# Attention scores computed as 32-row matmuls read straight from the K rows, with the P1 and P2 unit schedule re-cut

A Trainium2 kernel in raw Bass, reviewed for correctness before it was run.

## The reference

~~~python
import numpy as np
import jax
import jax.numpy as jnp
def _softmax(x, axis=-1):
    return jax.nn.softmax(x, axis=axis)
def _gelu(x):
    return jax.nn.gelu(x, approximate=True)
def _silu(x):
    return jax.nn.silu(x)
def _sigmoid(x):
    return jax.nn.sigmoid(x)
def _layernorm(x, axis=-1, eps=1e-05):
    m = jnp.mean(x, axis=axis, keepdims=True)
    v = jnp.var(x, axis=axis, keepdims=True)
    return (x - m) / jnp.sqrt(v + eps)
def _scatter_add(tgt, idx, src, axis=0):
    return tgt.at[idx].add(src)
def _segment_sum(src, seg, n):
    return jax.ops.segment_sum(src, seg, n)
kernel_name = 'mk_prb_d1_jaxref_r8_cf0fcd'
def setup_inputs(seed: int=0):
    np.random.seed(seed)
    _w = jnp.asarray
    def _L0_attn_setup():
        import jax, jax.numpy as jnp
        import numpy as np
        N_HEAD = 16
        NEG_INF = jnp.finfo(jnp.float32).min
        key = jax.random.key(seed)
        k1, k2, k3, k4 = jax.random.split(key, 4)
        B, T, C = (4, 256, 128)
        x = jax.random.normal(k1, (B, T, C), dtype=jnp.float32)
        w_attn = jax.random.normal(k2, (C, 3 * C), dtype=jnp.float32) * C ** (-0.5)
        w_proj = jax.random.normal(k3, (C, C), dtype=jnp.float32) * C ** (-0.5)
        decay_raw = jax.random.normal(k4, (N_HEAD,), dtype=jnp.float32)
        return {'x': x, 'w_attn': w_attn, 'w_proj': w_proj, 'decay_raw': decay_raw}
    _L0_attn_in = _L0_attn_setup()
    def _L0_ffn_setup():
        import jax, jax.numpy as jnp
        import numpy as np
        B, T, D = (2, 256, 128)
        E, DFF, TOPK = (8, 512, 2)
        TEMPERATURE = 1.0
        key = jax.random.key(seed)
        k_x, k_w1, k_w2, k_r = jax.random.split(key, 4)
        x = jax.random.normal(k_x, (B, T, D), dtype=jnp.float32)
        W1 = jax.random.normal(k_w1, (E, DFF, D), dtype=jnp.float32) * 0.02
        W2 = jax.random.normal(k_w2, (E, D, DFF), dtype=jnp.float32) * 0.02
        Wr = jax.random.normal(k_r, (E, D), dtype=jnp.float32) * 0.02
        return {'x': x, 'W1': W1, 'W2': W2, 'Wr': Wr}
    _L0_ffn_in = _L0_ffn_setup()
    _d = {'L0_attn_x': _L0_attn_in['x'], 'L0_attn_w_attn': _L0_attn_in['w_attn'], 'L0_attn_w_proj': _L0_attn_in['w_proj'], 'L0_attn_decay_raw': _L0_attn_in['decay_raw'], 'L0_ffn_W1': _L0_ffn_in['W1'], 'L0_ffn_W2': _L0_ffn_in['W2'], 'L0_ffn_Wr': _L0_ffn_in['Wr']}
    _x0 = _d['L0_attn_x']
    _d['L0_attn_x'] = jax.random.normal(jax.random.fold_in(jax.random.key(seed), 1), (8, 512, 128), dtype=_x0.dtype)
    del _x0
    return _d
def reference(L0_attn_x, L0_attn_w_attn, L0_attn_w_proj, L0_attn_decay_raw, L0_ffn_W1, L0_ffn_W2, L0_ffn_Wr):
    def _L0_attn_ref(x, w_attn, w_proj, decay_raw):
        import jax, jax.numpy as jnp
        import numpy as np
        N_HEAD = 16
        NEG_INF = jnp.finfo(jnp.float32).min
        B, T, C = x.shape
        H = N_HEAD
        D = C // H
        qkv = x @ w_attn
        q, k, v = jnp.split(qkv, 3, axis=-1)
        q = q.reshape(B, T, H, D).transpose(0, 2, 1, 3)
        k = k.reshape(B, T, H, D).transpose(0, 2, 1, 3)
        v = v.reshape(B, T, H, D).transpose(0, 2, 1, 3)
        idx = jnp.arange(T)
        causal = jnp.where(idx[None, :] > idx[:, None], NEG_INF, 0.0).astype(jnp.float32)
        decay = jax.nn.softplus(decay_raw)
        dist = jnp.maximum(idx[:, None] - idx[None, :], 0).astype(jnp.float32)
        log1p_dist = jnp.log1p(dist)
        logw = -jnp.log1p(decay[:, None, None] * log1p_dist)
        attn_mask = causal[None, :, :] + logw
        scores = jnp.einsum('bhqd,bhkd->bhqk', q, k) * (1.0 / jnp.sqrt(jnp.float32(D)))
        scores = scores + attn_mask[None]
        att = jax.nn.softmax(scores, axis=-1)
        y = jnp.einsum('bhqk,bhkd->bhqd', att, v)
        y = y.transpose(0, 2, 1, 3).reshape(B, T, C)
        return y @ w_proj
    def _L0_ffn_ref(x, W1, W2, Wr):
        import jax, jax.numpy as jnp
        import numpy as np
        B, T, D = (2, 256, 128)
        E, DFF, TOPK = (8, 512, 2)
        TEMPERATURE = 1.0
        logits = jnp.einsum('btd,ed->bte', x, Wr)
        probs = jax.nn.softmax(logits / TEMPERATURE, axis=-1)
        topk_vals, topk_idx = jax.lax.top_k(probs, TOPK)
        router_weights = topk_vals / topk_vals.sum(-1, keepdims=True)
        one_hot = jax.nn.one_hot(topk_idx, E, dtype=x.dtype)
        gate = jnp.einsum('btk,btke->bte', router_weights, one_hot)
        h = jax.nn.silu(jnp.einsum('btd,efd->btef', x, W1))
        y = jnp.einsum('btef,edf->bted', h, W2)
        out = jnp.einsum('bte,bted->btd', gate, y)
        return out
    x = L0_attn_x
    xn = _layernorm(x, axis=-1)
    x = x + _L0_attn_ref(xn, L0_attn_w_attn, L0_attn_w_proj, L0_attn_decay_raw) + _L0_ffn_ref(xn, L0_ffn_W1, L0_ffn_W2, L0_ffn_Wr)
    return x
_drawn_inputs = setup_inputs
def setup_inputs(seed=0):
    import zlib
    import numpy as np
    out = dict(_drawn_inputs(seed))
    spreads = {}
    factors = {}
    for name, (base, spread) in spreads.items():
        noise = np.random.default_rng([zlib.crc32(name.encode()), seed]).standard_normal(out[name].shape)
        drawn = base * np.exp(spread * noise) if base else spread * noise
        out[name] = jnp.asarray(drawn.astype(out[name].dtype))
    for name, factor in factors.items():
        out[name] = (out[name] * factor).astype(out[name].dtype)
    return out
~~~

## The kernel before

This version passed the check below.

Parts that the change does not touch are left out, as marked.

~~~python
from contextlib import ExitStack
import concourse.bass as bass
from concourse import mybir
F32 = mybir.dt.float32
F32R = mybir.dt.float32r
I32 = mybir.dt.int32
U32 = mybir.dt.uint32
BF16 = mybir.dt.bfloat16
ALU = mybir.AluOpType
ACT = mybir.ActivationFunctionType
AX = mybir.AxisListType
P = 128
BATCH, SEQ, C = 8, 512, 128
HEADS = 16
HD = C // HEADS
QUADS = 4
QROWS = P // QUADS
GROUPS = HEADS // QUADS
NGROUP = BATCH * GROUPS
TILES = SEQ // P
NTILE = BATCH * TILES
EXPERTS, DFF = 8, 512
FT = DFF // P
EPS = 1e-5
SCALE = float(HD) ** -0.5
NEG = -3.0e38
ROW_HI, ROW_LO, ROW_HI2 = 8, 16, 24
P1_UNITS = 10
P2_UNITS = 5
DVE_TILES, DVE_TILES_LAST, LAST_GROUPS = (3, 2), (1, 3, 2), 2
TILE_UNITS = {0: (0, 1), 1: (2, 3), 2: (4,), 3: (2, 3)}
TILE_COLS = {0: slice(0, 512), 1: slice(0, 384), 2: slice(0, 256), 3: slice(384, 512)}
DVE_BATCHES, POOL_BATCHES = (0, 1, 3, 4, 6, 7), (2, 5)
P1_ALL, P2_ALL = P1_UNITS * NGROUP, P2_UNITS * NGROUP
TOPK = 2
SECOND_PICK_SLOT = 3
SLOTS_USED = (BATCH * SEQ * TOPK + EXPERTS * (P - 1)) // P
SLOTS_UNROLL = 12
SLOT_LOOPS = -(-SLOTS_USED // SLOTS_UNROLL)
SLOTS = SLOT_LOOPS * SLOTS_UNROLL
RING = 6
ACT_UNROLL = 24
ROW = C + 2
TOKEN_ROW = 1 + ROW
NOWHERE = 1 << 20
NORM_PARTS = (slice(0, TILES), slice(TILES, NTILE))
PICKS_STEP, GAP_STEP = 12, 13
TWO23 = 8388608.0
LOOP_FIRST, LOOP_SLOTS, LOOP_TIMES = 5, 8, 3
LAST_SLOT = NGROUP + 5
def dve_tiles(at):
    return DVE_TILES_LAST if not at.looped and at.c >= NGROUP - LAST_GROUPS else DVE_TILES
def decay_done(at, tile):
    last_groups = 0 if dve_tiles(at) is DVE_TILES else at.c - (NGROUP - LAST_GROUPS)
    if tile in dve_tiles(at):
        return True, at.groups(len(DVE_TILES), 1 + dve_tiles(at).index(tile) + last_groups)
    return False, at.groups(4, (2, 4)[tile] - 2 * last_groups)
def slot_steps(n):
# ... lines 59 to 86 left out
    per_batch("XT", -3)
    step("P1", n, NGROUP, 6, 8)
    step("P2", n - 2, NGROUP, 3)
    step("MT", n - 1, NGROUP)
    step("PV", n - 3, NGROUP, 3)
    step("P1", n, NGROUP, 8, 10)
    step("NT", n - 4, NGROUP)
    step("P2", n - 2, NGROUP, 4)
    step("SC", n - SECOND_PICK_SLOT - 1, NTILE)
    if n == SECOND_PICK_SLOT:
        steps.append(("SR", 0))
    step("SL", n - SECOND_PICK_SLOT, NTILE)
    step("WL", n - NGROUP, GROUPS)
    return steps
PROLOGUE = [("KA", 0), ("QA", 0), ("K", 0), ("Q", 0)]
MISC_KINDS = ("QA", "KA", "V", "Q", "K", "MT", "NT", "YT", "PJ")
# ... lines 103 to 112 left out
MISC = misc_uses()
MISC_PERIOD = MISC["MT", 8 + 8] - MISC["MT", 8]
class At:
    def __init__(self, i, c):
        if isinstance(i, int):
            self.i, self.c, self.looped = 0, LOOP_SLOTS * i + c, False
        else:
            self.i, self.c, self.looped = i, c, True
    def groups(self, per, more=0):
        k = per * self.c + more
        return self.i * (per * LOOP_SLOTS) + k if self.looped else k
    def batches(self, per, more=0):
        k = per * (self.c // GROUPS) + more
        return self.i * (per * LOOP_SLOTS // GROUPS) + k if self.looped else k
    def misc(self, kind, more=0):
        k = MISC[kind, self.c] + more
        return self.i * MISC_PERIOD + k if self.looped else k
    def misc_before(self, kind, groups, more=0):
        k = MISC[kind, self.c - groups] + more
        return self.i * MISC_PERIOD + k if self.looped else k
    @property
    def g(self):
        return self.c % GROUPS
    def ring(self, size):
        return self.c % size
    @property
    def parity(self):
        return self.c // GROUPS % 2
def run_prologue(steps):
    for kind, d in PROLOGUE:
        if kind in steps:
            steps[kind](At(0, d))
def run_slots(eng, steps):
    def slot(i, c, n):
        for kind, d, *more in slot_steps(n):
# ... lines 148 to 157 left out
def build(nc, x_in, w_attn, w_proj, decay_raw, w1t, w2t, wrt, out):
    with ExitStack() as ctx:
        def sb(name, shape, dt=F32):
            return ctx.enter_context(nc.sbuf_tensor(name, shape, dt))
        def sem(name):
            return ctx.enter_context(nc.semaphore(name))
        xt_dram = nc.dram_tensor("xt_dram", (BATCH - 2, P, SEQ), F32).ap()
        rows_dram = nc.dram_tensor("rows_dram", (SLOTS * P, ROW), F32).ap()
        picked_dram = nc.dram_tensor("picked_dram", (BATCH * SEQ * TOPK, C), F32).ap()
        ps1 = ctx.enter_context(nc.psum_tensor("ps1", [P, 2, 512], F32))
        ps2 = ctx.enter_context(nc.psum_tensor("ps2", [P, 2, 2, 512], F32))
        psO = ctx.enter_context(nc.psum_tensor("psO", [P, 512], F32))
        psM = ctx.enter_context(nc.psum_tensor("psM", [P, 512], F32))
# ... lines 171 to 196 left out
        rstd = sb("rstd", [P, NTILE])
        xt = sb("xt", [P, 2, SEQ])
        values = sb("values", [P, 2, TILES, HEADS, QROWS])
        y = sb("y", [P, 2, TILES, C])
        yt = sb("yt", [P, SEQ])
        q_hi, q_lo, k_hi, k_lo = (sb(name, [P, SEQ], F32R) for name in ("q_hi", "q_lo", "k_hi", "k_lo"))
        q_rows = sb("q_rows", [P, 4, SEQ], F32R)
        k_rows = sb("k_rows", [P, 2, SEQ], F32R)
        k_heads = [sb(f"k_heads{r}", [P, QUADS, SEQ], F32R) for r in range(4)]
        neg_max = sb("neg_max", [P, 2, TILES, QUADS])
        max_cols = sb("max_cols", [P, 2, TILES, QUADS, QROWS])
        probs = sb("probs", [P, 2, P2_UNITS, 1024])
        start_used = [0]
        def early(*shape):
            n = 1
            for k in shape:
                n *= k
            a = start_used[0]
# ... lines 215 to 229 left out
        top1, top2, best, gap_exp, place = (early(NTILE) for _ in range(5))
        xt_early = early(BATCH - 2, SEQ)
        picked = probs[:].rearrange("p a u k -> p (a u k)")[:, 0:NTILE * TOPK * C].rearrange(
            "p (t k c) -> p t k c", k=TOPK, c=C)
        hidden, hidden_t = (probs[:].rearrange("p a u k -> p (a u k)")[:, a:a + 2 * DFF].rearrange(
            "p (r f) -> p r f", f=DFF) for a in (NTILE * TOPK * C, NTILE * TOPK * C + 2 * DFF))
        send_rows = [sb(f"send_rows{r}", [P, TOKEN_ROW]) for r in range(2)]
        slot_rows = [k_heads[0][:].bitcast(F32).rearrange("p q s -> p (q s)")[:, j * ROW:(j + 1) * ROW]
                     for j in range(RING)]
        slot_xt, slot_y8 = (values[:].rearrange("p a t h r -> p (a t h r)")[:, a:a + n * P].rearrange(
            "p (r c) -> p r c", c=P) for a, n in ((0, 2), (2 * P, RING)))
        slot_y = [slot_y8[:, j] for j in range(RING)]
        o_rows = sb("o_rows", [P, 2, SEQ])
        rden = sb("rden", [P, TILES, QUADS])
        rank = sb("rank", [P, EXPERTS])
        gate1 = sb("gate1", [P, NTILE])
# ... lines 246 to 249 left out
        places = sb("places", [P, TOPK, NTILE], I32)
        row_ids = sb("row_ids", [P, TOPK, NTILE], I32)
        expert_at = sb("expert_at", [P, SLOTS], I32)
        consts_dma = sem("consts_dma")
        first_x_loaded = sem("first_x_loaded")
        x_loaded = sem("x_loaded")
        zeroed = sem("zeroed")
        pool_consts = sem("pool_consts")
        w_rows_ready = sem("w_rows_ready")
        decay_ready = sem("decay_ready")
        wdist_log = sem("wdist_log")
        wdist_ready = sem("wdist_ready")
        wdist_causal = sem("wdist_causal")
        stats_ready = sem("stats_ready")
        var_ready = sem("var_ready")
        rstd_ready = sem("rstd_ready")
        xn_ready = sem("xn_ready")
        misc_full = sem("misc_full")
        misc_free = sem("misc_free")
        hi_ready = sem("hi_ready")
        k_loaded = sem("k_loaded")
        p1_full = sem("p1_full")
        p1_free = sem("p1_free")
        max_hi = sem("max_hi")
        max_ready = sem("max_ready")
        p2_full = sem("p2_full")
        exp_ready = sem("exp_ready")
        pool_probs = sem("pool_probs")
        dve_probs = sem("dve_probs")
# ... lines 279 to 317 left out
        def xt_start(b):
            return xt[:, b, :] if b < 2 else xt_early[:, b - 2, :]
        half, w2_rows = EXPERTS * DFF // 2, w2t.rearrange("e (f p) c -> p (e f) c", p=P)
        weight_parts = (
            (w1[:, :half], w1t[:, :half]), (w1[:, half:], w1t[:, half:]),
            (w2[:, :half].rearrange("p (f c) -> p f c", c=C), w2_rows[:, :EXPERTS * FT // 2]),
            (w2[:, half:].rearrange("p (f c) -> p f c", c=C), w2_rows[:, EXPERTS * FT // 2:]))
        def unit_heads(w):
            return range(QUADS) if w == 4 else range(2 * (w % 2), 2 * (w % 2) + 2)
        def apply_decay(eng, at, w, tile):
            heads = unit_heads(w)
            part = probs[:, at.ring(2), w, :].rearrange("p (h k) -> p h k", h=len(heads))[:, :, TILE_COLS[tile]]
            weights = wdist[:, at.g * QUADS + heads[0]:at.g * QUADS + heads[-1] + 1, 0:SEQ - tile * P]
            if tile in DVE_TILES:
                return eng.scalar_tensor_tensor(out=part, in0=part, scalar=1.0, in1=weights, op0=ALU.min,
                                                op1=ALU.mult)
            return eng.tensor_tensor(part, part, weights, ALU.mult)
        def add_picked(engine, eng, batches, summed):
            for n, b in enumerate(batches):
# ... lines 337 to 342 left out
        with nc.Block() as block:
            @block.sync
            def _(sp):
# ... lines 346 to 353 left out
                sp.dma_start(x_all[:, TILES:, :], x_in[1:].rearrange("b (t p) c -> p (b t) c", p=P)
                             ).then_inc(x_loaded, 16)
                sp.wait_ge(slot_table, 2)
                sp.dma_start(rows_dram.rearrange("(s p) c -> p s c", p=P),
                             empty_row[:].rearrange("p (s c) -> p s c", s=1).broadcast_to([P, SLOTS, ROW])
                             ).then_inc(filled, 16)
                sp.wait_ge(zeroed, 4)
                def k_step(at):
                    sp.wait_ge(misc_free, at.misc("K", 1))
                    for quad in range(QUADS):
                        rows = slice(quad * QROWS, (quad + 1) * QROWS)
                        sp.dma_start(k_heads[at.ring(4)][rows, quad, :].bitcast(F32),
                                     k_rows[rows, at.ring(2), :].bitcast(F32)).then_inc(k_loaded, 16)
                def xt_step(at):
                    sp.wait_ge(xt_stored, 16 * (BATCH - 2))
                    sp.wait_ge(misc_free, at.misc_before("K", GROUPS + 1, 1))
                    sp.dma_start(xt[:, at.parity, :],
                                 xt_dram[bass.ds(at.batches(1, -2), 1)].rearrange("b p s -> p (b s)")
                                 ).then_inc(xt_loaded, 16)
                run_prologue({"K": k_step})
                for b in range(2, BATCH):
                    sp.wait_ge(start_xt_ready, b + 1)
                    sp.dma_start(xt_dram[b - 2], xt_early[:, b - 2, :]).then_inc(xt_stored, 16)
                def send_load(at):
                    r = at.ring(2)
                    if at.looped or at.c >= 2:
                        sp.wait_ge(second_sent[r], at.groups(8, -8 * r))
                    sp.wait_ge(rows_ready, 2)
                    sp.dma_start(send_rows[r][:], xn_all[:, bass.ds(at.groups(1), 1), :].rearrange("p a c -> p (a c)")
                                 ).then_inc(send_loaded[r], 16)
                def weights_load(at):
                    last = At(0, NGROUP - GROUPS + at.c)
                    sp.wait_ge(pool_probs, decay_done(last, 0 if 1 in dve_tiles(last) else 1)[1])
                    sp.wait_ge(dve_probs, decay_done(last, 2)[1])
                    sp.dma_start(*weight_parts[at.c]).then_inc(w1_dma if at.c < 2 else w2_dma, 16)
                run_slots(sp, {"K": k_step, "XT": xt_step, "SL": send_load, "WL": weights_load})
                def load_rows(i, j):
                    sp.dma_start(slot_rows[j], rows_dram[bass.ds(i * (RING * P) + j * P, P), :]
                                 ).then_inc(rows_loaded[j], 16)
                sp.wait_ge(rows_sent, 16 * NTILE)
                for sent in second_sent:
                    sp.wait_ge(sent, 8 * NTILE)
                for j in range(RING):
                    load_rows(0, j)
                with sp.Fori(1, SLOTS // RING) as i:
# ... lines 399 to 401 left out
                for j in range(RING):
                    sp.wait_ge(y_sent[j], 16 * (SLOTS // RING))
                for b in range(BATCH):
                    sp.dma_start(picked[:, b * TILES:(b + 1) * TILES].rearrange("p t k c -> p t (k c)"),
# ... lines 406 to 417 left out
            def _(pool):
                nc.gpsimd.memset(ident[:], 1.0).then_inc(pool_consts, 1)
                nc.gpsimd.memset(mask_q[:], 0.0).then_inc(pool_consts, 1)
                nc.gpsimd.memset(mask_k[:], 0.0).then_inc(pool_consts, 1)
                nc.gpsimd.memset(minus_half[:], -0.5).then_inc(pool_consts, 1)
                nc.gpsimd.memset(ones[:], 1.0).then_inc(pool_consts, 1)
                nc.gpsimd.memset(empty_row[:], 0.0).then_inc(slot_table, 1)
                pool.wait_ge(slot_table, 1)
                nc.gpsimd.iota(empty_row[:, 0:1].bitcast(I32), pattern=[[0, 1]], base=NOWHERE, channel_multiplier=1
# ... lines 427 to 435 left out
                nc.gpsimd.iota(dist[:], pattern=[[1, SEQ]], base=0, channel_multiplier=-1,
                               allow_small_or_imprecise_dtypes=True).then_inc(ident_ready, 1)
                nc.gpsimd.iota(rank[:], pattern=[[-1, EXPERTS]], base=EXPERTS, channel_multiplier=0,
                               allow_small_or_imprecise_dtypes=True).then_inc(ident_ready, 1)
                pool.wait_ge(ident_ready, 1)
                nc.gpsimd.tensor_copy(ident_bf[:], ident[:]).then_inc(ident_ready, 1)
                nc.gpsimd.affine_select(out=before[:], in_=ones[:], compare_op=ALU.is_ge, fill=0.0, base=-1,
                                        pattern=[[1, P]], channel_multiplier=-1).then_inc(ident_ready, 1)
                nc.gpsimd.iota(slot_no[:], pattern=[[1, SLOTS]], base=0, channel_multiplier=0,
                               allow_small_or_imprecise_dtypes=True).then_inc(slot_table, 1)
                for k in range(TOPK):
                    nc.gpsimd.iota(row_ids[:, k, :], pattern=[[TOPK * P, NTILE]], base=k, channel_multiplier=TOPK
                                   ).then_inc(slot_table, 1)
                for t in k_heads:
                    nc.gpsimd.memset(t[:].bitcast(F32), 0.0).then_inc(zeroed, 1)
                for n, tiles in enumerate(NORM_PARTS):
                    pool.wait_ge(var_ready, 3 * n + 3)
                    nc.gpsimd.tensor_tensor(rstd[:, tiles], var_eps[:, tiles], minus_half[:, tiles], ALU.pow
                                            ).then_inc(rstd_ready, 1)
                for g in range(GROUPS):
                    pool.wait_ge(wdist_ready, g + 1)
# ... lines 457 to 468 left out
                def p2_step(at, w):
# ... lines 470 to 472 left out
                    if not at.looped and at.c < GROUPS:
                        pool.wait_ge(wdist_causal, at.c + 1)
                    pool.wait_ge(exp_ready, at.groups(P2_UNITS, w + 1))
                    apply_decay(nc.gpsimd, at, w, tile).then_inc(pool_probs, 1)
                def send_step(at):
                    pool.wait_ge(send_loaded[at.ring(2)], at.groups(8, 16 - 8 * at.ring(2)))
                    nc.gpsimd.nop(nofuse=True)
                    send_row(send_rows[at.ring(2)], second_sent[at.ring(2)])
                run_slots(pool, {"P2": p2_step, "SC": send_step})
                def slot(i, j):
# ... lines 483 to 485 left out
                    nc.gpsimd.indirect_dma_start(
                        out=picked_dram, out_offset=bass.IndirectOffsetOnAxis(
                            ap=slot_rows[j % RING][:, 0:1].bitcast(U32), axis=0),
                        in_=slot_y[j % RING], in_offset=None, bounds_check=last_row, oob_is_err=False
                    ).then_inc(y_sent[j % RING], 16)
                last_row = nc.gpsimd.to_reg(BATCH * SEQ * TOPK - 1)
                with pool.Fori(0, SLOT_LOOPS) as i:
# ... lines 493 to 496 left out
            def _(act):
                act.wait_ge(dve_init, 2)
                nc.scalar.activation(dec_exp[:], dec_abs[:], ACT.Exp, scale=-1.0).then_inc(act_init, 1)
                act.wait_ge(act_init, 1)
                nc.scalar.activation(dec_log[:], dec_exp[:], ACT.Ln, bias=1.0).then_inc(act_init, 1)
# ... lines 502 to 509 left out
                def decay_exp(g):
                    w = wdist[:, g * QUADS:(g + 1) * QUADS, :]
                    nc.scalar.activation(w, w, ACT.Exp, scale=-1.0).then_inc(wdist_ready, 1)
                def hi_step(kind, hi):
                    def step(at):
                        act.wait_ge(misc_full, at.misc(kind, 1))
                        nc.scalar.activation(hi[:], psM[:], ACT.Copy).then_inc(hi_ready, 1)
                    return step
                def q_step(at):
                    act.wait_ge(misc_full, at.misc("Q", 1))
                    nc.scalar.activation(q_rows[:, at.ring(4), :], psM[:], ACT.Copy).then_inc(misc_free, 1)
                def k_step(at):
                    act.wait_ge(misc_full, at.misc("K", 1))
                    nc.scalar.activation(k_rows[:, at.ring(2), :], psM[:], ACT.Identity,
                                         bias=one_row_k[:, 0:1]).then_inc(misc_free, 1)
                def v_step(at):
                    act.wait_ge(misc_full, at.misc("V", 1))
                    nc.scalar.activation(values[:, at.parity, :, :, 0:HD],
                                         psM[:].rearrange("p (t h d) -> p t h d", t=TILES, h=HEADS),
                                         ACT.Copy).then_inc(misc_free, 1)
                def p2_step(at, w):
                    act.wait_ge(p2_full, at.groups(P2_UNITS, w + 1))
                    nc.scalar.activation(probs[:, at.ring(2), w, :],
                                         ps2[:, (at.c * P2_UNITS + w) % 2].rearrange("p a b -> p (a b)"),
                                         ACT.Exp).then_inc(exp_ready, 1)
                def pv_step(at, chunk):
                    if chunk == 3:
                        act.wait_ge(pv_full, at.groups(1, 1))
                        nc.scalar.activation(o_rows[:, at.ring(2), :], psO[:], ACT.Copy).then_inc(o_ready, 1)
                def yt_step(at):
                    act.wait_ge(misc_full, at.misc("YT", 1))
                    nc.scalar.activation(yt[:], psM[:], ACT.Copy).then_inc(misc_free, 1)
                parts = {"QA": hi_step("QA", q_hi), "KA": hi_step("KA", k_hi), "Q": q_step, "K": k_step,
                         "V": v_step, "P2": p2_step, "PV": pv_step, "YT": yt_step}
                for b in range(BATCH):
                    act.wait_ge(start_xt_full, b + 1)
                    nc.scalar.activation(xt_start(b), ps1[:, b % 2], ACT.Copy).then_inc(start_xt_ready, 1)
                    if b == 0:
                        act.wait_ge(row_masks, 1)
# ... lines 549 to 553 left out
                act.wait_ge(gates_step, GAP_STEP)
                nc.scalar.activation(gap_exp[:], gap_exp[:], ACT.Exp).then_inc(gap_ready, 1)
                act.wait_ge(xt_stored, 16 * (BATCH - 2))
                act.wait_ge(filled, 16)
                run_slots(act, parts)
                def slot(i, j):
                    s = i * ACT_UNROLL + j
                    act.wait_ge(up_full, s + 1)
                    nc.scalar.activation(hidden[:, j % 2], ps1[:, j % 2], ACT.Silu).then_inc(hidden_ready, 1)
                with act.Fori(0, SLOTS // ACT_UNROLL) as i:
                    for j in range(ACT_UNROLL):
                        slot(i, j)
            @block.vector
            def _(dve):
# ... lines 568 to 614 left out
                def lo_step(number, hi, lo):
                    def step(at):
                        dve.wait_ge(hi_ready, at.batches(2, number))
                        nc.vector.tensor_tensor(lo[:], psM[:], hi[:].bitcast(F32), ALU.subtract).then_inc(misc_free, 1)
                    return step
                all_heads = {"QA": lo_step(2, q_hi, q_lo), "KA": lo_step(1, k_hi, k_lo)}
# ... lines 621 to 697 left out
                v.tensor_copy(expert_at[:], slot_expert[:]).then_inc(slot_table, 1)
                def p1_step(at, u0, u1):
                    for u in range(u0, u1):
                        bank = ps1[:, u % 2]
                        r = at.ring(2)
                        dve.wait_ge(p1_full, at.groups(P1_UNITS, u + 1))
                        pair, v = u // 5, u % 5
                        if v < 2:
                            todo = [(bank[:, 0:512], neg_max[:, r, 3, 2 * pair + v:2 * pair + v + 1])]
                        elif v < 4:
                            q = 2 * pair + v - 2
                            todo = [(bank[:, 0:384], neg_max[:, r, 2, q:q + 1]),
                                    (bank[:, 384:512], neg_max[:, r, 0, q:q + 1])]
                        else:
                            todo = [(bank.rearrange("p (h k) -> p h k", h=2),
                                     neg_max[:, r, 1, 2 * pair:2 * pair + 2])]
                        for src, dst in todo:
                            last = nc.vector.tensor_reduce(dst, src, AX.X, ALU.max, negate=True)
                        last.then_inc(p1_free, 1)
                def send_second(at):
                    dve.wait_ge(rows_sent, 16 * NTILE)
                    set_rows(1, gate2)
                def hl_step(at):
                    dve.wait_ge(p1_free, at.groups(P1_UNITS, P1_UNITS))
                    r = at.ring(2)
                    hi = max_cols[:, r, :, :, 0]
                    nc.vector.tensor_copy(hi.bitcast(F32R), neg_max[:, r]).then_inc(max_hi, 1)
                    dve.wait_ge(max_hi, at.groups(1, 1))
                    nc.vector.tensor_tensor(max_cols[:, r, :, :, 1], neg_max[:, r], hi,
                                            ALU.subtract).then_inc(max_ready, 1)
                def mt_step(at):
                    dve.wait_ge(misc_full, at.misc("MT", 1))
                    q = q_rows[:, at.ring(4), :]
                    nc.vector.tensor_tensor(q, psM[:], q.bitcast(F32), ALU.add).then_inc(misc_free, 1)
                def dw_step(at, tiles):
                    if not at.looped and at.c < GROUPS:
                        dve.wait_ge(wdist_causal, at.c + 1)
                    for tile in dve_tiles(at):
                        if tile in tiles:
                            dve.wait_ge(exp_ready, at.groups(P2_UNITS, TILE_UNITS[tile][-1] + 1))
                            for w in TILE_UNITS[tile]:
                                last = apply_decay(nc.vector, at, w, tile)
                            last.then_inc(dve_probs, 1)
                def nt_step(at):
                    dve.wait_ge(misc_full, at.misc("NT", 1))
                    o = psM[:].rearrange("p (t q r) -> p t q r", t=TILES, q=QUADS)
                    nc.vector.reciprocal(rden[:], o[:, :, :, HD]).then_inc(den_ready, 1)
                    dve.wait_ge(den_ready, at.groups(1, 1))
                    c0 = at.g * QUADS * HD
                    nc.vector.tensor_tensor(
                        y[:, at.parity, :, c0:c0 + QUADS * HD].rearrange("p t (q d) -> p t q d", q=QUADS),
                        o[:, :, :, 0:HD],
                        rden[:].rearrange("p t (q a) -> p t q a", a=1).broadcast_to([P, TILES, QUADS, HD]),
                        ALU.mult).then_inc(misc_free, 1)
                def pj_step(at):
                    dve.wait_ge(misc_full, at.misc("PJ", 1))
                    x = x_all[:, bass.ds(at.batches(TILES), TILES), :]
                    nc.vector.tensor_tensor(x, psM[:].rearrange("p (t c) -> p t c", t=TILES), x,
                                            ALU.add).then_inc(misc_free, 1)
                run_slots(dve, {**all_heads, "P1": p1_step, "HL": hl_step, "MT": mt_step, "DW": dw_step, "SR": send_second, "NT": nt_step,
                                "PJ": pj_step})
                def token_copy(i, j):
                    dve.wait_ge(slot_xt_full, i * SLOTS_UNROLL + j + 1)
                    v.tensor_copy(slot_xt[:, j % 2], psM[:, 0:P]).then_inc(slot_xt_ready, 1)
                def slot(i, j, last=False):
                    s = i * SLOTS_UNROLL + j
                    dve.wait_ge(turned_full, s + 1)
                    v.tensor_copy(hidden_t[:, j % 2], ps2[:, 0, j % 2]).then_inc(turned_ready, 1)
                    if not (last and j >= SLOTS_UNROLL - 2):
                        token_copy(i, j + 2)
# ... lines 768 to 779 left out
            def _(pe):
# ... lines 781 to 783 left out
                def misc_use(at, kind):
                    if MISC[kind, at.c] or at.looped:
                        pe.wait_ge(misc_free, at.misc(kind))
                def transposes(src):
                    for t in range(TILES):
# ... lines 789 to 796 left out
                def all_heads_step(kind, w):
                    def step(at):
                        misc_use(at, kind)
                        if kind == "KA" and (at.looped or at.c >= 2 * GROUPS):
                            pe.wait_ge(xt_loaded, at.batches(16, -16))
                        mm(psM[:], w, xt[:, at.parity, :], start=True, stop=True).then_inc(misc_full, 1)
                    return step
                def v_step(at):
# ... lines 805 to 809 left out
                def rows_step(kind, hi_to, hi, lo_to, lo):
                    def step(at):
                        misc_use(at, kind)
                        mm(psM[:], hi_to[:, at.g, :], hi[:], start=True, stop=False)
                        mm(psM[:], lo_to[:, at.g, :], lo[:], start=False, stop=True).then_inc(misc_full, 1)
                    return step
                def p1_step(at, u0, u1):
                    q = q_rows[:, at.ring(4), :]
                    k = k_heads[at.ring(4)]
                    def scores(dst, tile, quad, first=True):
                        n = (tile + 1) * P
                        mm(dst[:, 0:n], q[:, tile * P:n], k[:, quad, 0:n], start=first, stop=False)
                    def mask(dst, blocks):
                        return mm(dst, ident_bf[:], mask_q[:, 0:blocks * P], start=False, stop=True)
                    if u0 == 0:
                        pe.wait_ge(misc_free, at.misc("Q", 1))
                        pe.wait_ge(k_loaded, at.groups(64, 64))
                    for u in range(u0, u1):
                        if at.looped or at.c * P1_UNITS + u >= 2:
                            pe.wait_ge(p1_free, at.groups(P1_UNITS, u - 1))
                        bank = ps1[:, u % 2]
                        pair, v = u // 5, u % 5
                        if v < 2:
                            scores(bank, 3, 2 * pair + v)
                            last = mask(bank[:, 384:512], 1)
                        elif v < 4:
                            scores(bank[:, 0:384], 2, 2 * pair + v - 2)
                            scores(bank[:, 384:512], 0, 2 * pair + v - 2, first=False)
                            last = mask(bank[:, 256:512], 2)
                        else:
                            scores(bank[:, 0:256], 1, 2 * pair)
                            scores(bank[:, 256:512], 1, 2 * pair + 1, first=False)
                            last = mask(bank.rearrange("p (h k) -> p h k", h=2)[:, :, P:2 * P], 2)
                        last.then_inc(p1_full, 1)
                def mt_step(at):
                    misc_use(at, "MT")
                    pe.wait_ge(max_ready, at.groups(1, 1))
                    transposes(lambda t: max_cols[:, at.ring(2), t].rearrange("p q r -> p (q r)"))
                def p2_step(at, w):
                    q = q_rows[:, at.ring(4), :]
                    k = k_heads[at.ring(4)]
                    if w == 0:
                        pe.wait_ge(misc_free, at.misc("MT", 1))
                    if at.looped or at.c * P2_UNITS + w >= 2:
                        pe.wait_ge(exp_ready, at.groups(P2_UNITS, w - 1))
                    pair = ps2[:, (at.c * P2_UNITS + w) % 2]
                    def scores(dst, tile, quad, first=True):
                        a = tile * P
                        return mm(dst, k[:, quad, a:a + P], q[:, a:], start=first, stop=w == 4)
                    def mask(dst):
                        return mm(dst, ident_bf[:], mask_k[:], start=False, stop=True)
                    masks = []
                    for s, quad in enumerate(unit_heads(w)):
                        if w < 2:
                            scores(pair[:, s, :], 0, quad)
                            masks.append(pair[:, s, 0:P])
                        elif w < 4:
                            scores(pair[:, s, 0:384], 1, quad)
                            scores(pair[:, s, 384:512], 3, quad, first=False)
                            masks.append(pair[:, s, 0:P])
                        else:
                            last = scores(pair[:, s // 2, s % 2 * 256:s % 2 * 256 + 256], 2, quad)
                    for dst in masks:
                        last = mask(dst)
                    last.then_inc(p2_full, 1)
                def pv_step(at, chunk):
                    if chunk == 0 and (at.looped or at.c > 0):
                        pe.wait_ge(o_ready, at.groups(1))
                    tile = (0, 1, 3, 2)[chunk]
                    on_dve, done = decay_done(at, tile)
                    pe.wait_ge(dve_probs if on_dve else pool_probs, done)
                    for quad in range(QUADS):
                        unit, a, n = {0: (quad // 2, quad % 2 * 512, 512), 1: (2 + quad // 2, quad % 2 * 512, 384),
# ... lines 883 to 888 left out
                def nt_step(at):
                    misc_use(at, "NT")
                    pe.wait_ge(o_ready, at.groups(1, 1))
                    transposes(lambda t: o_rows[:, at.ring(2), t * P:(t + 1) * P])
                def yt_step(at):
# ... lines 894 to 920 left out
                mm(psO[:, 0:256], before[:], picks, start=True, stop=True)
                mm(psO[:, 256:512], ones[:], picks, start=True, stop=True).then_inc(counts_full, 1)
                run_slots(pe, parts)
                pe.wait_ge(slot_table, 6)
                pe.wait_ge(misc_free, len(MISC))
                pe.wait_ge(exp_ready, P2_ALL)
                pe.wait_ge(p1_free, P1_ALL)
                def positive(s, less):
                    return not isinstance(s, int) or s - less >= 0
# ... lines 930 to 932 left out
                def turn_tokens(i, j):
                    s = i * SLOTS_UNROLL + j
                    pe.wait_ge(rows_loaded[j % RING], i * (SLOTS_UNROLL // RING * 16) + (j // RING + 1) * 16)
                    if positive(s, 1):
                        pe.wait_ge(slot_xt_ready, s)
                    nc.tensor.transpose(psM[:, 0:P], slot_rows[j % RING][:, 2:], ident[:]).then_inc(slot_xt_full, 1)
                def up(i, j, at):
                    s = i * SLOTS_UNROLL + j
# ... lines 941 to 983 left out
def kernel(L0_attn_x, L0_attn_w_attn, L0_attn_w_proj, L0_attn_decay_raw, L0_ffn_W1, L0_ffn_W2, L0_ffn_Wr):
# ... lines 985 to 998 left out
    args = [nc.dram_tensor(k, v.shape, mybir.dt.from_np(v.dtype), kind="ExternalInput").ap() for k, v in arrays.items()]
    out = nc.dram_tensor("out", (BATCH, SEQ, C), F32, kind="ExternalOutput").ap()
# ... lines 1001 to 1003 left out
~~~

## The change

Each head occupies 32 rows of `q_rows` and `k_rows`, so its scores can be a 32-row matmul on its own row group of the array. The four zero-padded `k_heads` buffers, their memsets and the per-head DMAs are removed. P1 grows from 10 to 12 units and P2 from 5 to 6, so neighbouring matmuls use different row groups and write different PSUM banks. `k_rows` becomes a ring of four, `slot_rows` gets its own buffer, and `probs` keeps its five-part layout.

~~~diff
--- before.py
+++ after.py
@@ -24,14 +24,16 @@
 EPS = 1e-5
 SCALE = float(HD) ** -0.5
 NEG = -3.0e38
 ROW_HI, ROW_LO, ROW_HI2 = 8, 16, 24
-P1_UNITS = 10
-P2_UNITS = 5
+P1_UNITS = 12
+P2_UNITS = 6
 DVE_TILES, DVE_TILES_LAST, LAST_GROUPS = (3, 2), (1, 3, 2), 2
-TILE_UNITS = {0: (0, 1), 1: (2, 3), 2: (4,), 3: (2, 3)}
+TILE_UNITS = {0: (0, 1), 1: (2, 3), 2: (4, 5), 3: (2, 3)}
+TILE_PARTS = {0: (0, 1), 1: (2, 3), 2: (4,), 3: (2, 3)}
 TILE_COLS = {0: slice(0, 512), 1: slice(0, 384), 2: slice(0, 256), 3: slice(384, 512)}
 DVE_BATCHES, POOL_BATCHES = (0, 1, 3, 4, 6, 7), (2, 5)
+PROB_PARTS = 5
 P1_ALL, P2_ALL = P1_UNITS * NGROUP, P2_UNITS * NGROUP
 TOPK = 2
 SECOND_PICK_SLOT = 3
 SLOTS_USED = (BATCH * SEQ * TOPK + EXPERTS * (P - 1)) // P
@@ -91,8 +93,10 @@
     step("PV", n - 3, NGROUP, 3)
     step("P1", n, NGROUP, 8, 10)
     step("NT", n - 4, NGROUP)
     step("P2", n - 2, NGROUP, 4)
+    step("P1", n, NGROUP, 10, 12)
+    step("P2", n - 2, NGROUP, 5)
     step("SC", n - SECOND_PICK_SLOT - 1, NTILE)
     if n == SECOND_PICK_SLOT:
         steps.append(("SR", 0))
     step("SL", n - SECOND_PICK_SLOT, NTILE)
@@ -200,13 +204,12 @@
         y = sb("y", [P, 2, TILES, C])
         yt = sb("yt", [P, SEQ])
         q_hi, q_lo, k_hi, k_lo = (sb(name, [P, SEQ], F32R) for name in ("q_hi", "q_lo", "k_hi", "k_lo"))
         q_rows = sb("q_rows", [P, 4, SEQ], F32R)
-        k_rows = sb("k_rows", [P, 2, SEQ], F32R)
-        k_heads = [sb(f"k_heads{r}", [P, QUADS, SEQ], F32R) for r in range(4)]
+        k_rows = sb("k_rows", [P, 4, SEQ], F32R)
         neg_max = sb("neg_max", [P, 2, TILES, QUADS])
         max_cols = sb("max_cols", [P, 2, TILES, QUADS, QROWS])
-        probs = sb("probs", [P, 2, P2_UNITS, 1024])
+        probs = sb("probs", [P, 2, PROB_PARTS, 1024])
         start_used = [0]
         def early(*shape):
             n = 1
             for k in shape:
@@ -233,10 +236,10 @@
             "p (t k c) -> p t k c", k=TOPK, c=C)
         hidden, hidden_t = (probs[:].rearrange("p a u k -> p (a u k)")[:, a:a + 2 * DFF].rearrange(
             "p (r f) -> p r f", f=DFF) for a in (NTILE * TOPK * C, NTILE * TOPK * C + 2 * DFF))
         send_rows = [sb(f"send_rows{r}", [P, TOKEN_ROW]) for r in range(2)]
-        slot_rows = [k_heads[0][:].bitcast(F32).rearrange("p q s -> p (q s)")[:, j * ROW:(j + 1) * ROW]
-                     for j in range(RING)]
+        slot_rows_all = sb("slot_rows", [P, RING, ROW])
+        slot_rows = [slot_rows_all[:, j, :] for j in range(RING)]
         slot_xt, slot_y8 = (values[:].rearrange("p a t h r -> p (a t h r)")[:, a:a + n * P].rearrange(
             "p (r c) -> p r c", c=P) for a, n in ((0, 2), (2 * P, RING)))
         slot_y = [slot_y8[:, j] for j in range(RING)]
         o_rows = sb("o_rows", [P, 2, SEQ])
@@ -252,9 +255,8 @@
         expert_at = sb("expert_at", [P, SLOTS], I32)
         consts_dma = sem("consts_dma")
         first_x_loaded = sem("first_x_loaded")
         x_loaded = sem("x_loaded")
-        zeroed = sem("zeroed")
         pool_consts = sem("pool_consts")
         w_rows_ready = sem("w_rows_ready")
         decay_ready = sem("decay_ready")
         wdist_log = sem("wdist_log")
@@ -266,9 +268,8 @@
         xn_ready = sem("xn_ready")
         misc_full = sem("misc_full")
         misc_free = sem("misc_free")
         hi_ready = sem("hi_ready")
-        k_loaded = sem("k_loaded")
         p1_full = sem("p1_full")
         p1_free = sem("p1_free")
         max_hi = sem("max_hi")
         max_ready = sem("max_ready")
@@ -321,12 +322,12 @@
         weight_parts = (
             (w1[:, :half], w1t[:, :half]), (w1[:, half:], w1t[:, half:]),
             (w2[:, :half].rearrange("p (f c) -> p f c", c=C), w2_rows[:, :EXPERTS * FT // 2]),
             (w2[:, half:].rearrange("p (f c) -> p f c", c=C), w2_rows[:, EXPERTS * FT // 2:]))
-        def unit_heads(w):
-            return range(QUADS) if w == 4 else range(2 * (w % 2), 2 * (w % 2) + 2)
+        def part_heads(part):
+            return range(QUADS) if part == 4 else range(2 * (part % 2), 2 * (part % 2) + 2)
         def apply_decay(eng, at, w, tile):
-            heads = unit_heads(w)
+            heads = part_heads(w)
             part = probs[:, at.ring(2), w, :].rearrange("p (h k) -> p h k", h=len(heads))[:, :, TILE_COLS[tile]]
             weights = wdist[:, at.g * QUADS + heads[0]:at.g * QUADS + heads[-1] + 1, 0:SEQ - tile * P]
             if tile in DVE_TILES:
                 return eng.scalar_tensor_tensor(out=part, in0=part, scalar=1.0, in1=weights, op0=ALU.min,
@@ -356,22 +357,14 @@
                 sp.wait_ge(slot_table, 2)
                 sp.dma_start(rows_dram.rearrange("(s p) c -> p s c", p=P),
                              empty_row[:].rearrange("p (s c) -> p s c", s=1).broadcast_to([P, SLOTS, ROW])
                              ).then_inc(filled, 16)
-                sp.wait_ge(zeroed, 4)
-                def k_step(at):
-                    sp.wait_ge(misc_free, at.misc("K", 1))
-                    for quad in range(QUADS):
-                        rows = slice(quad * QROWS, (quad + 1) * QROWS)
-                        sp.dma_start(k_heads[at.ring(4)][rows, quad, :].bitcast(F32),
-                                     k_rows[rows, at.ring(2), :].bitcast(F32)).then_inc(k_loaded, 16)
                 def xt_step(at):
                     sp.wait_ge(xt_stored, 16 * (BATCH - 2))
                     sp.wait_ge(misc_free, at.misc_before("K", GROUPS + 1, 1))
                     sp.dma_start(xt[:, at.parity, :],
                                  xt_dram[bass.ds(at.batches(1, -2), 1)].rearrange("b p s -> p (b s)")
                                  ).then_inc(xt_loaded, 16)
-                run_prologue({"K": k_step})
                 for b in range(2, BATCH):
                     sp.wait_ge(start_xt_ready, b + 1)
                     sp.dma_start(xt_dram[b - 2], xt_early[:, b - 2, :]).then_inc(xt_stored, 16)
                 def send_load(at):
@@ -385,9 +378,9 @@
                     last = At(0, NGROUP - GROUPS + at.c)
                     sp.wait_ge(pool_probs, decay_done(last, 0 if 1 in dve_tiles(last) else 1)[1])
                     sp.wait_ge(dve_probs, decay_done(last, 2)[1])
                     sp.dma_start(*weight_parts[at.c]).then_inc(w1_dma if at.c < 2 else w2_dma, 16)
-                run_slots(sp, {"K": k_step, "XT": xt_step, "SL": send_load, "WL": weights_load})
+                run_slots(sp, {"XT": xt_step, "SL": send_load, "WL": weights_load})
                 def load_rows(i, j):
                     sp.dma_start(slot_rows[j], rows_dram[bass.ds(i * (RING * P) + j * P, P), :]
                                  ).then_inc(rows_loaded[j], 16)
                 sp.wait_ge(rows_sent, 16 * NTILE)
@@ -445,10 +438,8 @@
                                allow_small_or_imprecise_dtypes=True).then_inc(slot_table, 1)
                 for k in range(TOPK):
                     nc.gpsimd.iota(row_ids[:, k, :], pattern=[[TOPK * P, NTILE]], base=k, channel_multiplier=TOPK
                                    ).then_inc(slot_table, 1)
-                for t in k_heads:
-                    nc.gpsimd.memset(t[:].bitcast(F32), 0.0).then_inc(zeroed, 1)
                 for n, tiles in enumerate(NORM_PARTS):
                     pool.wait_ge(var_ready, 3 * n + 3)
                     nc.gpsimd.tensor_tensor(rstd[:, tiles], var_eps[:, tiles], minus_half[:, tiles], ALU.pow
                                             ).then_inc(rstd_ready, 1)
@@ -519,20 +510,25 @@
                     act.wait_ge(misc_full, at.misc("Q", 1))
                     nc.scalar.activation(q_rows[:, at.ring(4), :], psM[:], ACT.Copy).then_inc(misc_free, 1)
                 def k_step(at):
                     act.wait_ge(misc_full, at.misc("K", 1))
-                    nc.scalar.activation(k_rows[:, at.ring(2), :], psM[:], ACT.Identity,
+                    nc.scalar.activation(k_rows[:, at.ring(4), :], psM[:], ACT.Identity,
                                          bias=one_row_k[:, 0:1]).then_inc(misc_free, 1)
                 def v_step(at):
                     act.wait_ge(misc_full, at.misc("V", 1))
                     nc.scalar.activation(values[:, at.parity, :, :, 0:HD],
                                          psM[:].rearrange("p (t h d) -> p t h d", t=TILES, h=HEADS),
                                          ACT.Copy).then_inc(misc_free, 1)
                 def p2_step(at, w):
                     act.wait_ge(p2_full, at.groups(P2_UNITS, w + 1))
-                    nc.scalar.activation(probs[:, at.ring(2), w, :],
-                                         ps2[:, (at.c * P2_UNITS + w) % 2].rearrange("p a b -> p (a b)"),
-                                         ACT.Exp).then_inc(exp_ready, 1)
+                    if w < 4:
+                        nc.scalar.activation(probs[:, at.ring(2), w, :],
+                                             ps2[:, w % 2].rearrange("p a b -> p (a b)"),
+                                             ACT.Exp).then_inc(exp_ready, 1)
+                    else:
+                        out = probs[:, at.ring(2), 4, (w - 4) * 512:(w - 3) * 512]
+                        nc.scalar.activation(out.rearrange("p (a b) -> p a b", a=2), ps2[:, w % 2, :, 0:256],
+                                             ACT.Exp).then_inc(exp_ready, 1)
                 def pv_step(at, chunk):
                     if chunk == 3:
                         act.wait_ge(pv_full, at.groups(1, 1))
                         nc.scalar.activation(o_rows[:, at.ring(2), :], psO[:], ACT.Copy).then_inc(o_ready, 1)
@@ -700,18 +696,13 @@
                     for u in range(u0, u1):
                         bank = ps1[:, u % 2]
                         r = at.ring(2)
                         dve.wait_ge(p1_full, at.groups(P1_UNITS, u + 1))
-                        pair, v = u // 5, u % 5
-                        if v < 2:
-                            todo = [(bank[:, 0:512], neg_max[:, r, 3, 2 * pair + v:2 * pair + v + 1])]
-                        elif v < 4:
-                            q = 2 * pair + v - 2
-                            todo = [(bank[:, 0:384], neg_max[:, r, 2, q:q + 1]),
-                                    (bank[:, 384:512], neg_max[:, r, 0, q:q + 1])]
-                        else:
-                            todo = [(bank.rearrange("p (h k) -> p h k", h=2),
-                                     neg_max[:, r, 1, 2 * pair:2 * pair + 2])]
+                        kind, q = u % 6 // 2, 2 * (u // 6) + u % 2
+                        todo = {0: [(bank[:, 0:512], neg_max[:, r, 3, q:q + 1])],
+                                1: [(bank[:, 0:384], neg_max[:, r, 2, q:q + 1]),
+                                    (bank[:, 384:512], neg_max[:, r, 0, q:q + 1])],
+                                2: [(bank[:, 0:256], neg_max[:, r, 1, q:q + 1])]}[kind]
                         for src, dst in todo:
                             last = nc.vector.tensor_reduce(dst, src, AX.X, ALU.max, negate=True)
                         last.then_inc(p1_free, 1)
                 def send_second(at):
@@ -734,9 +725,9 @@
                         dve.wait_ge(wdist_causal, at.c + 1)
                     for tile in dve_tiles(at):
                         if tile in tiles:
                             dve.wait_ge(exp_ready, at.groups(P2_UNITS, TILE_UNITS[tile][-1] + 1))
-                            for w in TILE_UNITS[tile]:
+                            for w in TILE_PARTS[tile]:
                                 last = apply_decay(nc.vector, at, w, tile)
                             last.then_inc(dve_probs, 1)
                 def nt_step(at):
                     dve.wait_ge(misc_full, at.misc("NT", 1))
@@ -813,65 +804,55 @@
                         mm(psM[:], hi_to[:, at.g, :], hi[:], start=True, stop=False)
                         mm(psM[:], lo_to[:, at.g, :], lo[:], start=False, stop=True).then_inc(misc_full, 1)
                     return step
                 def p1_step(at, u0, u1):
-                    q = q_rows[:, at.ring(4), :]
-                    k = k_heads[at.ring(4)]
-                    def scores(dst, tile, quad, first=True):
+                    first, kind = 2 * (u0 // 6), u0 % 6 // 2
+                    def scores(unit, tile, col, start=True):
+                        rows = slice((first + unit) * QROWS, (first + unit + 1) * QROWS)
                         n = (tile + 1) * P
-                        mm(dst[:, 0:n], q[:, tile * P:n], k[:, quad, 0:n], start=first, stop=False)
-                    def mask(dst, blocks):
-                        return mm(dst, ident_bf[:], mask_q[:, 0:blocks * P], start=False, stop=True)
+                        mm(ps1[:, unit, col:col + n], q_rows[rows, at.ring(4), tile * P:n],
+                           k_rows[rows, at.ring(4), 0:n], start=start, stop=False)
+                    def mask(unit, col, blocks):
+                        mm(ps1[:, unit, col:col + blocks * P], ident_bf[:], mask_q[:, 0:blocks * P], start=False,
+                           stop=True).then_inc(p1_full, 1)
                     if u0 == 0:
                         pe.wait_ge(misc_free, at.misc("Q", 1))
-                        pe.wait_ge(k_loaded, at.groups(64, 64))
-                    for u in range(u0, u1):
-                        if at.looped or at.c * P1_UNITS + u >= 2:
-                            pe.wait_ge(p1_free, at.groups(P1_UNITS, u - 1))
-                        bank = ps1[:, u % 2]
-                        pair, v = u // 5, u % 5
-                        if v < 2:
-                            scores(bank, 3, 2 * pair + v)
-                            last = mask(bank[:, 384:512], 1)
-                        elif v < 4:
-                            scores(bank[:, 0:384], 2, 2 * pair + v - 2)
-                            scores(bank[:, 384:512], 0, 2 * pair + v - 2, first=False)
-                            last = mask(bank[:, 256:512], 2)
-                        else:
-                            scores(bank[:, 0:256], 1, 2 * pair)
-                            scores(bank[:, 256:512], 1, 2 * pair + 1, first=False)
-                            last = mask(bank.rearrange("p (h k) -> p h k", h=2)[:, :, P:2 * P], 2)
-                        last.then_inc(p1_full, 1)
+                    for unit in range(2):
+                        if at.looped or at.c * P1_UNITS + u0 + unit >= 2:
+                            pe.wait_ge(p1_free, at.groups(P1_UNITS, u0 + unit - 1))
+                        scores(unit, 3 - kind, 0)
+                    for unit in range(2):
+                        if kind == 1:
+                            scores(unit, 0, 384, start=False)
+                    for unit in range(2):
+                        mask(unit, (384, 256, 128)[kind], (1, 2, 1)[kind])
                 def mt_step(at):
                     misc_use(at, "MT")
                     pe.wait_ge(max_ready, at.groups(1, 1))
                     transposes(lambda t: max_cols[:, at.ring(2), t].rearrange("p q r -> p (q r)"))
                 def p2_step(at, w):
-                    q = q_rows[:, at.ring(4), :]
-                    k = k_heads[at.ring(4)]
                     if w == 0:
                         pe.wait_ge(misc_free, at.misc("MT", 1))
                     if at.looped or at.c * P2_UNITS + w >= 2:
                         pe.wait_ge(exp_ready, at.groups(P2_UNITS, w - 1))
-                    pair = ps2[:, (at.c * P2_UNITS + w) % 2]
-                    def scores(dst, tile, quad, first=True):
+                    pair = ps2[:, w % 2]
+                    def scores(tile, col, start=True):
                         a = tile * P
-                        return mm(dst, k[:, quad, a:a + P], q[:, a:], start=first, stop=w == 4)
-                    def mask(dst):
-                        return mm(dst, ident_bf[:], mask_k[:], start=False, stop=True)
-                    masks = []
-                    for s, quad in enumerate(unit_heads(w)):
-                        if w < 2:
-                            scores(pair[:, s, :], 0, quad)
-                            masks.append(pair[:, s, 0:P])
-                        elif w < 4:
-                            scores(pair[:, s, 0:384], 1, quad)
-                            scores(pair[:, s, 384:512], 3, quad, first=False)
-                            masks.append(pair[:, s, 0:P])
-                        else:
-                            last = scores(pair[:, s // 2, s % 2 * 256:s % 2 * 256 + 256], 2, quad)
-                    for dst in masks:
-                        last = mask(dst)
+                        for s in range(2):
+                            rows = slice((2 * (w % 2) + s) * QROWS, (2 * (w % 2) + s + 1) * QROWS)
+                            last = mm(pair[:, s, col:col + SEQ - a], k_rows[rows, at.ring(4), a:a + P],
+                                      q_rows[rows, at.ring(4), a:], start=start, stop=w >= 4)
+                        return last
+                    if w < 2:
+                        scores(0, 0)
+                    elif w < 4:
+                        scores(1, 0)
+                        scores(3, 384, start=False)
+                    else:
+                        last = scores(2, 0)
+                    if w < 4:
+                        for s in range(2):
+                            last = mm(pair[:, s, 0:P], ident_bf[:], mask_k[:], start=False, stop=True)
                     last.then_inc(p2_full, 1)
                 def pv_step(at, chunk):
                     if chunk == 0 and (at.looped or at.c > 0):
                         pe.wait_ge(o_ready, at.groups(1))
~~~

## The check

The check is the build for the chip, then a run in the instruction-level simulator with its race detector on. The run must end, and the outputs must be finite and agree with the reference within bounds. The ways it can end:

A. it passes
B. a data race: two accesses to the same memory (SBUF, PSUM or DRAM) that nothing orders, a PSUM bank conflict among them
C. a semaphore race: a wait that different increments can meet, or an increment or clear that is not ordered with a wait and can change what the wait sees
D. deadlock or hang: instructions wait on each other for ever, whether the build finds the cycle, the simulator stops, or the run times out
E. NaN or inf turns up in an output or on the way
F. wrong values: finite, but they differ from the reference by more than the check allows
G. a read of memory that was never written or still holds another tile's data, or an access out of bounds
H. the build refuses the kernel: no space, an operand or instruction that the hardware rules do not allow, or a check of the builder such as low-precision accumulation
I. the chip stops the program with an error

## The review, before the run

**PSUM banks under row tiling.** The Trainium skill's PSUM page says two row tiles may not write one bank and quadrant at the same time.
- In P1, `ps1[:, unit]` takes only head `first + unit`. Its second score block for kind 1 uses the same rows. A full-height mask and a `p1_free` wait come before heads 2 and 3 take the banks.
- In P2, bank `ps2[:, w % 2, s]` always belongs to head `2 * (w % 2) + s`.
- No bank sees two row tiles in flight. `start=False` blocks follow a `start=True` in the same bank, so clear bits make them overwrite.

**`k_rows` reuse (ring 4).** ACT writes K(c) after its `misc_full`.
- The prologue does only `("K", 0)`, and the old `k_heads` ring had the same lifetime, so K(n+1) belongs to slot n.
- It overwrites group n-3, whose last P2 unit is now unit 5 of slot n-1, earlier in PE order. `q_rows` relies on the same chain.

**`k_rows` read by P1.** With `k_loaded` gone, only `pe.wait_ge(misc_free, at.misc("Q", 1))` protects it. This suffices if K precedes Q in each slot. The prologue has that order, and the old DMA latency favoured it; the slot lines are not shown. P2 waits for MT, which is later than both.

**Orderings lost with `zeroed` and `k_loaded`.**
- `ident_bf`, `mask_q` and `mask_k` were also ordered before P1 through the memsets. PE reads `before` ahead of `run_slots`, and Pool writes `before` after `ident_bf`. A wait for `before` covers `ident_bf`, and the masks too if they are finished in the hidden lines above it.
- SP no longer waits for each K. `xt_step` keeps its own `misc_before("K", GROUPS + 1, 1)`, the last group of batch b-2. That covers KA and QA, and V if it runs by that batch's third slot.

**Counts.**
- `p1_full` and `p1_free` get 12 per group. Unit u waits for 12c+u-1, which is exactly the release of unit u-2.
- `exp_ready` gets 6 per group, and P2 waits for 6c+w-1.
- Since 6 is even, `w % 2` equals the old running parity.
- `P1_ALL` and `P2_ALL` become 384 and 192.
- DVE waits for unit 5 before tile 2 through `TILE_UNITS[2] = (4, 5)`, but applies only part 4 through `TILE_PARTS`.
- `pool_probs` keeps its old counts per group if Pool's hidden test skips w=5. `w // 2` gives tile 2, which is in both DVE lists.

**Deadlock.** The new steps end a slot in the same order on every engine. HL(c) cannot be in slot c: the old P1 8–10 already followed every hidden step. HL therefore follows P1 10–12. DW for tile 2 likewise falls in the slot after P2.

**Layout.**
- P1 maps u to `kind = u % 6 // 2` and `q = 2 * (u // 6) + u % 2`, the same on PE and DVE.
- Masks at 384, 256 and 128 cover the diagonals of tile 3, tiles 2 and 0, and tile 1.
- P2 units 4 and 5 write columns 0:512 and 512:1024 of part 4, so head h stays at 256h, as PV and decay expect.
- ACT reads only columns 0:256, all of them written.

**Reuse of `probs`.** P2(c) follows PV(c-2) on PE, so the ring of 2 holds.

**Numerics.** The old product multiplied other heads' rows by zero, so the sum is unchanged. The max rows lie inside each 32-row block.

**Space.** 32 KiB per partition is freed; about 7 KiB is added.

**Build.** float32r operands start at partitions 0, 32, 64 and 96. The Trainium skill's TensorE page allows those row positions and measures four row tiles. `mm` passes no explicit position in the visible calls, so the builder must derive it.

**Least trust:** the single `misc_free` wait in P1 that now stands for K too, then the operands at partition 96.

A 68%, B 11%, C 2%, D 3%, E 1%, F 4%, G 3%, H 7%, I 1%

Forecast: A.

## The result

The version passed the check. It also gave the right result on a Trainium2 chip.

## Which parts matter

Each of these was run through the same check:

- the change without its part at lines 532 to 738 (from `nc.scalar.activation(probs[:, at.ring(2), w, :],`) of the kernel before: was refused by the build ("IndexError: index 5 for dimension 2 is out of range [0, 5) for [128, 2, 5, 1024]. Note bass does not support negative indexing. /   line 549, in _: run_slots(act, parts) /   line 155, in run_slots: slot(0, n, n)")

## Why

**PSUM banks.** P1 puts head `first + unit` alone in `ps1[:, unit]`. For kind 1, `scores(unit, 0, 384, start=False)` uses the same 32 rows. The next `start=True` in that bank follows the `p1_free` wait. In P2, bank `pair[:, s]` with `pair = ps2[:, w % 2]` always holds head `2 * (w % 2) + s`, and `exp_ready` guards its reuse. Two heads of one step sharing a bank could have put two row tiles there at once (not run).

**Counts.**
- P1 unit u of group c waits for 12c + u - 1 releases, which is exactly the release of unit u - 2.
- P2 waits for 6c + w - 1 in the same way. Because 6 is even, `w % 2` can replace the running parity on both PE and ACT. Five units would not have allowed that.
- PE now ignores `u1` and always does `for unit in range(2)`, while DVE still loops over `range(u0, u1)`. The visible steps (6, 8), (8, 10) and (10, 12) are even-aligned pairs. A wider step would leave DVE waiting for a `p1_full` that had not been issued.

**Six units over five parts.** `P2_UNITS` is 6 but `probs` keeps `PROB_PARTS = 5`, so ACT writes units 4 and 5 into halves of part 4.
- One run decides this point. Without lines 532 to 738 the build refused the kernel with "index 5 for dimension 2 is out of range [0, 5)", raised under `run_slots(act, parts)`.
- That run stopped in the ACT block. It says nothing of the DVE edits in the same range, the P1 reductions and `TILE_PARTS`.
- By reading, `TILE_UNITS[2] = (4, 5)` makes DVE wait for unit 5 before it multiplies the whole of part 4. Waiting for unit 4 alone would let it touch a half that ACT is still writing (not run).

**Ring of four for `k_rows`.** If K(n+1) belongs to slot n, it takes the place of group n-3.
- The last reader of group n-3 is P2 unit 5 in slot n-1, earlier on PE than the matmul whose `misc_full` releases ACT's write.
- With a ring of three, K(n+1) would replace group n-2, whose P2 units 3, 4 and 5 stand later in slot n. With the former two, it would replace a group whose P2 had not begun. Neither was run.

**K ready before P1.** `psM` is one bank, and each `misc_use` waits for all earlier uses to be freed.
- K is not in the visible tail of a slot, and MT(n-1) is. So, if K(n+1) belongs to slot n, MT's `misc_use` in slot n already waits for K(n+1) on PE, ahead of P1(n+1) in slot n+1. That covers groups 2 and up.
- Group 0 is covered by the prologue order, K then Q.
- Group 1 rests on slot lines left out above. The pass, with the race detector on, speaks for them.

**Zeros no longer needed.** ACT writes all 128 partitions of `q_rows` and `k_rows`, and each score matmul reads only its head's 32 rows. Nothing depends on the cleared `k_heads`. `slot_rows`, which lived inside `k_heads[0]`, has its own tensor of 3120 bytes per partition.

**Not settled.** The pass does not say which hidden wait now orders `ident_bf`, `mask_q` and `mask_k` ahead of PE. It does not say how much slack the schedule has. No timing is shown, so a gain in speed is not established.

## On a chip

The Trainium skill's PSUM page says that row tiles writing one bank and quadrant together raise an error on the chip, or silently give wrong sums for very narrow outputs. Nothing shown says whether the simulator models matmuls of different row groups running at once, so its pass alone would leave that open. The right result on a Trainium2 chip supports the bank assignment read from the code, for the runs made there.

## The review in hindsight

The forecast was right. The deciding steps were the bank-by-bank count of row tiles, the ring of four against P2 unit 5 of the slot before, and the exact counts 12c+u-1 and 6c+w-1. It also saw that `TILE_UNITS` and `TILE_PARTS` must differ for tile 2.

Two gaps remain. It gave least trust to the `misc_free` wait that "now stands for K too" and left it to hidden slot order. The visible `misc_use(at, "MT")` nearly closes this: MT(n-1) in slot n waits on PE for every earlier use of `psM`, K(n+1) included, before P1(n+1). With K(n+1) in slot n, only group 1 needs the lines left out.

It also did not notice that PE's `p1_step` no longer uses `u1`. The fixed `for unit in range(2)` is right only if every P1 step covers two units from an even start. The three visible steps do so, and the old unit order gave no such requirement.

The question of `ident_bf` and the masks was rightly left conditional.

## What to carry to other kernels

When a loop's unit count stops matching the part count of the buffer it fills, follow every index and wait that used the old number: here one group of edits left out made the build refuse index 5 of a five-part buffer. Keep separate tables for what to wait for and what to process once two units share one part. When matmuls move to 32-row groups, list which row group writes each PSUM bank and what lies between two different ones.
